# A change to a kernel

A Trainium2 kernel in Tile for eight cores. Each change is traced through the code before it is run; then its result is given, and at the end why.

## The inputs

From the reference program:

~~~python
kernel_name = 'mk_conv_preact_d1_conv_nchw512_d28a3c'
_drawn_inputs = setup_float32
def setup_float32(seed: int = 0):
    np.random.seed(seed)
    _w = jnp.asarray
    def _rec_inputs():
        import jax
        import jax.numpy as jnp
        _gk = jax.random.key(0)
        x = -0.0002928 + 1 * jax.random.normal(jax.random.fold_in(_gk, 1), (4, 512, 64, 32), jnp.float32)
        return x
    x = _rec_inputs()
    def _L0_conv_setup():
        import jax, jax.numpy as jnp
        import numpy as np
        HEADS = 8
        EPS = 1e-05
        def _layernorm(x, gamma, beta):
            mu = jnp.mean(x, axis=-1, keepdims=True)
            var = jnp.var(x, axis=-1, keepdims=True)
            return (x - mu) * jax.lax.rsqrt(var + EPS) * gamma + beta
        key = jax.random.key(0)
        ks = jax.random.split(key, 4)
        dim = 512
        x = jax.random.normal(ks[0], (4, dim, 64, 32), dtype=jnp.float32)
        w_qkv = jax.random.normal(ks[1], (dim, 3 * dim), dtype=jnp.float32) * dim ** (-0.5)
        b_qkv = jnp.zeros((3 * dim,), jnp.float32)
        w_out = jax.random.normal(ks[2], (dim, dim), dtype=jnp.float32) * dim ** (-0.5)
        b_out = jnp.zeros((dim,), jnp.float32)
        gamma1 = jnp.ones((dim,), jnp.float32)
        beta1 = jnp.zeros((dim,), jnp.float32)
        gamma2 = jnp.ones((dim,), jnp.float32)
        beta2 = jnp.zeros((dim,), jnp.float32)
        return {'x': x, 'w_qkv': w_qkv, 'b_qkv': b_qkv, 'w_out': w_out, 'b_out': b_out, 'gamma1': gamma1, 'beta1': beta1, 'gamma2': gamma2, 'beta2': beta2}
    _L0_conv_all = _L0_conv_setup()
    _L0_conv_in = {k: v for k, v in _L0_conv_all.items() if k in ('w_qkv', 'b_qkv', 'w_out', 'b_out', 'gamma1', 'beta1', 'gamma2', 'beta2', )}
    del _L0_conv_all
    return {
        "x": x,
        "L0_conv_w_qkv": _L0_conv_in["w_qkv"],
        "L0_conv_b_qkv": _L0_conv_in["b_qkv"],
        "L0_conv_w_out": _L0_conv_in["w_out"],
        "L0_conv_b_out": _L0_conv_in["b_out"],
        "L0_conv_gamma1": _L0_conv_in["gamma1"],
        "L0_conv_beta1": _L0_conv_in["beta1"],
        "L0_conv_gamma2": _L0_conv_in["gamma2"],
        "L0_conv_beta2": _L0_conv_in["beta2"],
    }
def setup_float32(seed=0):
    import zlib
    import numpy as np
    out = dict(_drawn_inputs(seed))
    spreads = {'L0_conv_b_qkv': (0.0, 0.1),
     'L0_conv_b_out': (0.0, 0.1),
     'L0_conv_gamma1': (1.0, 0.2),
     'L0_conv_beta1': (0.0, 0.1),
     'L0_conv_gamma2': (1.0, 0.2),
     'L0_conv_beta2': (0.0, 0.1)}
    factors = {}
    for name, (base, spread) in spreads.items():
        noise = np.random.default_rng([zlib.crc32(name.encode()), seed]).standard_normal(out[name].shape)
        drawn = base * np.exp(spread * noise) if base else spread * noise
        out[name] = jnp.asarray(drawn.astype(out[name].dtype))
    for name, factor in factors.items():
        out[name] = (out[name] * factor).astype(out[name].dtype)
    return out
def setup_inputs():
    return {k: jnp.asarray(v).astype(jnp.bfloat16) for k, v in setup_float32(0).items()}
~~~

## The kernel

This version passes the check below. Parts that the changes do not touch are left out, as marked.

~~~python
import ml_dtypes
import numpy as np
from concourse import bass, mybir
from concourse.replica_groups import get_cc_xor_peer_info
F32 = mybir.dt.float32
BF16 = mybir.dt.bfloat16
ACT = mybir.ActivationFunctionType
OP = mybir.AluOpType
ENG = mybir.EngineType
C = 512
CT = 4
TOK = 1024
DH = 64
NP = 4
KT = 8
NL = 4
LW = TOK // NL
CHUNKS = [(0, 256), (256, 256), (512, 256), (768, 128), (896, 128)]
NC_ = len(CHUNKS)
LAST = NC_ - 1
OUT = [(256, 1280), (512, 1536), (0, 1792), (768, 1152), (896, 1024)]
GROUPS = [list(range(8))]
SCALE = DH ** -0.5
SAFE_LO = 2.0 ** -60
SAFE_HI = 2.0 ** 60
def input_shard_spec():
    return {"x": (("core_a", "core_b"), None, "hbm", None)}
def kernel(tc, ins, outs):
# ... lines 29 to 32 left out
    with (
        tc.tile_pool(name="const", bufs=1) as cp,
        tc.tile_pool(name="work", bufs=2) as wp,
        tc.tile_pool(name="pt", bufs=12) as ptp,
        tc.tile_pool(name="sc", bufs=3, space=bass.MemoryType.PSUM) as scp,
        tc.tile_pool(name="acc", bufs=1, space=bass.MemoryType.PSUM) as accp,
        tc.tile_pool(name="tmp", bufs=1, space=bass.MemoryType.PSUM) as tmpp,
    ):
        x_sb = cp.tile([128, CT, TOK], BF16, name="x_sb")
        xh = cp.tile([128, CT, TOK], BF16, name="xh")
        res = x_sb
        wraw = cp.tile([128, CT, 3 * C], BF16, name="wraw")
        wg = cp.tile([128, CT, 3 * C], BF16, name="wg")
        woraw = cp.tile([128, CT, C], BF16, name="woraw")
        spare = wraw[:].rearrange("p t f -> p (t f)")
        wo = spare[:, 0:CT * C].rearrange("p (t f) -> p t f", t=CT)
        vecs = cp.tile([28, 128], BF16, name="vecs")
        vt = cp.tile([128, 28], F32, name="vt")
        vtb = cp.tile([128, 28], BF16, name="vtb")
        bvb = cp.tile([128, C], BF16, name="bvb")
        vbias = cp.tile([128, C], BF16, name="vbias")
        qb = cp.tile([128, NP], F32, name="qb")
        cvec = cp.tile([128, CT], F32, name="cvec")
        ident = cp.tile([128, 128], BF16, name="ident")
        ones = cp.tile([128, 512], BF16, name="ones")
        onec = cp.tile([128, 128], BF16, name="onec")
        gmat = cp.tile([128, 128], F32, name="gmat")
        eps = cp.tile([128, 1], F32, name="eps")
        stat = cp.tile([128, CT, 2], F32, name="stat")
        stat_r = cp.tile([128, CT, 2], F32, name="stat_r")
        NZ = sum(2 * NP * w // 128 for _, w in CHUNKS)
        rzs = cp.tile([128, NZ], F32, name="rzs")
        unsafe = cp.tile([1, 1], F32, name="unsafe")
        unsafe_r = cp.tile([1, 8, 1], F32, name="unsafe_r")
        unsafe_n = cp.tile([1, 1], mybir.dt.int32, name="unsafe_n")
        ks = [[cp.tile([128, TOK], BF16, name=f"k{s}_{p}") for p in range(NP)] for s in "or"]
        vs = [[cp.tile([128, KT, 2, DH + 1], BF16, name=f"v{s}_{p}") for p in range(NP)] for s in "or"]
        qs = [cp.tile([128, TOK], BF16, name=f"q_{p}") for p in range(NP)]
        o_sb = [spare[:, 2048 + 4 * q0:2048 + 4 * (q0 + w)].rearrange("p (i f) -> p i f", f=C) for q0, w in CHUNKS]
        allf = [cp.tile([128, 7, CT, w], BF16, name=f"allf{i}") for i, (_, w) in enumerate(CHUNKS[:LAST])]
        allf.append(cp.tile([128, 4, CT, 2, CHUNKS[LAST][1]], BF16, name="allfl"))
        fin = [cp.tile([128, CT, w], BF16, name=f"fin{i}")[:] for i, (_, w) in enumerate(CHUNKS[:LAST])]
# ... lines 75 to 77 left out
        with tc.collective(replica_groups=GROUPS, sems=5 + 2 * NP + 2 * NC_, shared_outs=shared) as cc:
            s_stat, s_k0b, s_n2, s_f2, s_u, *rest = cc.sems
            s_k, s_v, s_n, s_f = rest[:NP], rest[NP:2 * NP], rest[2 * NP:2 * NP + NC_], rest[2 * NP + NC_:]
            def to_sibling(dst, src, sem):
                n = 0
                for arm in tc.SwitchCoreId([ENG.Pool], n=128):
                    peer = get_cc_xor_peer_info(arm.logical, 1)
                    n = peer.peer_dma_mask.bit_count()
                    cc.remote_dma(dst, src, remote_sem=sem, pid=peer.peer_pid,
                                  routing_id=peer.peer_routing_id, dma_engine_mask=peer.peer_dma_mask)
                cc.wait_inc(sem, n, acquire=[dst])
            def far(r):
                return r >= 4
            def arrivals(base, rs):
                return sum(get_cc_xor_peer_info(base + i, i).peer_dma_mask.bit_count() for i in rs)
            def send(arm, dst, src, sem):
                peer = get_cc_xor_peer_info(arm.logical, arm.logical % 8)
                cc.remote_dma(dst, src, remote_sem=sem, pid=peer.peer_pid, routing_id=peer.peer_routing_id,
                              dma_engine_mask=peer.peer_dma_mask)
# ... lines 97 to 103 left out
                    def put_out(i):
                        o = OUT[ci][i % 2]
                        nc.sync.dma_start(out=out_d[i // 2, :, :, o:o + w], in_=allf[ci][:, i - 1] if i else fin[ci])
# ... lines 107 to 111 left out
            def to_rank0_last():
                o, w, dst = OUT[LAST][0], CHUNKS[LAST][1], allf[LAST]
                halves = [(range(2 * h, 2 * h + 2), *sems) for h, sems in enumerate(((s_n[LAST], s_f[LAST]), (s_n2, s_f2)))]
                for arm in tc.SwitchCoreId([ENG.Pool, ENG.SP], n=128):
                    r = arm.logical % 8
                    for ts, near_s, far_s in halves:
                        if r:
                            for t in ts:
                                send(arm, dst[:, r // 2, t, r % 2, :], fin[LAST][:, t], far_s if far(r) else near_s)
                            continue
                        t0, t1 = ts[0], ts[-1] + 1
# ... lines 123 to 129 left out
            for t in (3, 0, 1, 2):
                nc.scalar.dma_start(out=x_sb[:, t, 0:512], in_=x_d[128 * t:128 * (t + 1), 256:768])
            x_t = x_d.rearrange("(t p) q -> p t q", p=128)
            nc.sync.dma_start(out=x_sb[:, :, 512:768], in_=x_t[:, :, bass.ds(half * 768, 256)])
            nc.sync.dma_start(out=x_sb[:, :, 768:896], in_=x_t[:, :, bass.ds((1 - half) * 640 + 128, 128)])
            nc.sync.dma_start(out=x_sb[:, :, 896:1024], in_=x_t[:, :, bass.ds((1 - half) * 896, 128)])
            wq_d = ins["L0_conv_w_qkv"].rearrange("(t p) f -> p t f", p=128)
            def load_w(j, a, b):
                nc.sync.dma_start(out=wraw[:, :, C * j + a:C * j + b], in_=wq_d[:, :, C * j + a:C * j + b])
            def load_vec(i, name, n0=0):
                nc.gpsimd.dma_start(out=vecs[4 * i:4 * i + 4, :], in_=ins["L0_conv_" + name][n0:n0 + C].rearrange("(t p) -> t p", p=128))
            load_w(1, 0, 128)
            load_w(0, 0, 128)
            grp = np.arange(128) // 16
            nc.gpsimd.dma_start(out=ident[:], in_=nc.inline_tensor(np.eye(128).astype(ml_dtypes.bfloat16), name="ident_c")[:])
            load_vec(0, "gamma1")
            load_vec(1, "beta1")
# ... lines 147 to 149 left out
            load_vec(4, "b_out")
            nc.gpsimd.dma_start(out=gmat[:], in_=nc.inline_tensor(((grp[:, None] == grp[None, :]) / 32.0).astype(np.float32), name="gmat_c")[:])
            nc.vector.memset(ones[:], 1.0)
            nc.vector.memset(onec[:], 1.0 / C)
            nc.vector.memset(eps[:], 1e-5)
            for p in range(NP):
                nc.vector.memset(vs[0][p][:, :, :, DH:DH + 1], 1.0)
            gam1, bet1, gam2, bet2, bo, bq = (vt[:, 4 * i:4 * i + 4] for i in range(6))
            bet1b, bet2b = vtb[:, 4:8], vtb[:, 12:16]
            def tmp_ps(shape=(128, 512), dt=F32):
                return tmpp.tile(list(shape), dt, name="tmp")
            def scale_w(j, p0, p1, eng, ts=range(CT)):
                for t in ts:
                    cs = slice(C * j + 128 * p0, C * j + 128 * p1)
                    if eng is nc.scalar:
                        nc.scalar.activation(wg[:, t, cs], wraw[:, t, cs], ACT.Copy, scale=gam1[:, t:t + 1])
                    else:
                        eng.tensor_scalar(wg[:, t, cs], wraw[:, t, cs], gam1[:, t:t + 1], None, OP.mult)
            def warm(n, mv=None):
                ps = accp.tile([128, 512], F32, name="acc")
                for _ in range(n):
                    nc.tensor.matmul(ps[:], ones[:, 0:128], ones[:] if mv is None else mv, start=True, stop=True)
            with tc.manual_schedule(engines={ENG.PE, ENG.Activation, ENG.DVE}):
                bs = wp.tile([128, 3, 4, 6], F32, name="bs", bufs=1)
                junk = xh[:, 0, 0:512]
                part = wp.tile([128, 3, 2], F32, name="part", bufs=1)
                for t in (0, 1, 2):
                    for j in (0, 1):
                        nc.vector.bn_stats(bs[:, t, j, :], x_sb[:, t, 256 * j:256 * (j + 1)])
                for j, cs in enumerate((slice(0, 512), slice(512, 768), slice(768, 1024))):
                    jk = junk[:, 0:cs.stop - cs.start]
                    nc.scalar.activation(jk, x_sb[:, 3, cs], ACT.Copy, scale=1.0 / TOK, accum_out=part[:, j, 0:1])
                    nc.scalar.activation(jk, x_sb[:, 3, cs], ACT.Square, scale=1.0 / 32.0, accum_out=part[:, j, 1:2])
                for t in (0, 1, 2):
                    nc.vector.bn_stats(bs[:, t, 2, :], x_sb[:, t, 512:768])
                for t in (0, 1, 2):
                    if t == 2:
                        nc.vector.tensor_tensor(part[:, 0, :], part[:, 0, :], part[:, 1, :], OP.add)
                        nc.vector.tensor_tensor(stat[:, 3, :], part[:, 0, :], part[:, 2, :], OP.add)
                    nc.vector.bn_stats(bs[:, t, 3, :], x_sb[:, t, 768:1024])
                    nc.vector.bn_aggr(stat[:, t, :], bs[:, t])
                msq = wp.tile([128, 3], F32, name="msq", bufs=1)
                nc.vector.tensor_tensor(msq[:], stat[:, 0:3, 0], stat[:, 0:3, 0], OP.mult)
                nc.vector.tensor_tensor(stat[:, 0:3, 1], stat[:, 0:3, 1], msq[:], OP.add)
                to_sibling(stat_r[:], stat[:], s_stat)
                for dst in (wraw[:, 0, C + 128:C + 129], wraw[:, 0, 2 * C:2 * C + 1], bvb[:, 0:1], wraw[:, 0, 128:129], woraw[:, 0, 0:1]):
                    nc.vector.tensor_copy(dst, stat[:, 0, 0:1])
                load_w(2, 0, C)
                load_w(1, 128, C)
                nc.sync.dma_start(out=bvb[:], in_=ins["L0_conv_b_qkv"][2 * C:3 * C].unsqueeze(0).partition_broadcast(128))
                load_w(0, 128, C)
                nc.sync.dma_start(out=woraw[:], in_=ins["L0_conv_w_out"].rearrange("(t p) f -> p t f", p=128))
                def put_vecs(a, b):
                    pv = tmp_ps((128, 28), BF16)
                    nc.tensor.transpose(pv[:, 0:b], vecs[0:b, :], ident[0:b, 0:b])
                    nc.vector.tensor_copy(vtb[:, a:b], pv[:, a:b])
                    nc.vector.tensor_copy(vt[:, a:b], vtb[:, a:b])
                def prep_bias(p0, p1, ps=None):
                    if ps is None:
                        ps = tmp_ps((128, NP))
                    for m in range(p0, p1):
                        for t in range(CT):
                            nc.tensor.matmul(ps[:, m:m + 1], wraw[:, t, 128 * m:128 * (m + 1)], bet1b[:, t:t + 1], start=t == 0, stop=t == CT - 1)
                    nc.vector.tensor_tensor(qb[:, p0:p1], ps[:, p0:p1], vt[:, 20 + p0:20 + p1], OP.add)
                warm(8, x_sb[:, 3, 0:512])
                put_vecs(0, 24)
                warm(6)
                scale_w(0, 0, 1, nc.scalar)
                scale_w(1, 0, 1, nc.vector)
                scale_w(2, 0, 1, nc.gpsimd)
                prep_bias(0, 1)
                def centre_mm(j):
                    m = scp.tile([128, 1024], F32, name="sc")
                    for t in range(CT):
                        nc.tensor.matmul(m[:, 0:128], onec[:], wg[:, t, C * j:C * j + 128], start=t == 0, stop=t == CT - 1)
                    return m
                def centre(j, m):
                    nc.vector.tensor_tensor(wg[:, :, C * j:C * j + 128], wg[:, :, C * j:C * j + 128],
                                            m[:, 0:128].unsqueeze(1).to_broadcast([128, CT, 128]), OP.subtract)
                k_mean, q_mean = centre_mm(1), centre_mm(0)
                centre(1, k_mean)
                gp = tmp_ps((128, CT, 2))
                for st_, first_ in ((stat, True), (stat_r, False)):
                    nc.tensor.matmul(gp[:].rearrange("p a b -> p (a b)"), gmat[:], st_[:].rearrange("p a b -> p (a b)"), start=first_, stop=not first_)
                gv = wp.tile([128, CT], F32, name="gv", bufs=1)
                ga = cp.tile([128, CT], F32, name="ga")
                gd = cp.tile([128, CT], F32, name="gd")
                nc.scalar.activation(gv[:], gp[:, :, 0], ACT.Square)
                nc.vector.tensor_tensor(gv[:], gp[:, :, 1], gv[:], OP.subtract)
                centre(0, q_mean)
                nc.scalar.activation(ga[:], gv[:], ACT.Ln, bias=eps[:])
                nc.scalar.activation(ga[:], ga[:], ACT.Exp, scale=-0.5)
                nc.vector.scalar_tensor_tensor(gd[:], gp[:, :, 0], -1.0, ga[:], OP.mult, OP.mult)
                ln = {}
                def ln_gt(j, ts):
                    cs = slice(LW * j, LW * (j + 1))
                    if j not in ln:
                        ln[j] = {n: wp.tile([128, CT, LW], BF16, name=n) for n in ("gt", "g2")}
                    for t in ts:
                        nc.vector.tensor_scalar(ln[j]["gt"][:, t, :], x_sb[:, t, cs], ga[:, t:t + 1], gd[:, t:t + 1], OP.mult, OP.add)
                def ln_g2(j, ts):
                    gt, g2 = ln[j]["gt"], ln[j]["g2"]
                    nc.vector.tensor_tensor(g2[:, ts, :], gt[:, ts, :], gt[:, ts, :], OP.mult)
                def ln_sq(j, t):
                    nc.scalar.activation(ln[j]["g2"][:, t, :], x_sb[:, t, LW * j:LW * (j + 1)], ACT.Square, scale=ga[:, t:t + 1], bias=gd[:, t:t + 1])
                def ln_sum(j):
                    d = ln[j]
                    if j < 2:
                        d["sm"], d["sq"] = tmp_ps((128, LW))[:], scp.tile([128, 1024], F32, name="sc")[:, 0:LW]
                    else:
                        ps = tmp_ps((128, 2, LW))
                        d["sm"], d["sq"] = ps[:, 0, :], ps[:, 1, :]
                    for t in (2, 3, 0, 1):
                        nc.tensor.matmul(d["sm"], onec[:], d["gt"][:, t, :], start=t == 2, stop=t == 1)
                    for t in (0, 1, 2, 3):
                        nc.tensor.matmul(d["sq"], onec[:], d["g2"][:, t, :], start=t == 0, stop=t == 3)
                def ln_m2(j):
                    d = ln[j]
                    d["m2"] = wp.tile([128, LW], F32, name="m2")
                    nc.scalar.activation(d["m2"][:], d["sm"], ACT.Square)
                def ln_mu(j):
                    d = ln[j]
                    d["mu"] = wp.tile([128, LW], BF16, name="mu")
                    nc.scalar.activation(d["mu"][:], d["sm"], ACT.Copy)
                def ln_var(j):
                    d = ln[j]
                    nc.vector.tensor_tensor(d["sq"], d["sq"], d["m2"][:], OP.subtract)
                def ln_rstd(j):
                    d = ln[j]
                    d["rr"] = wp.tile([128, LW], BF16, name="rr")
                    nc.scalar.activation(d["sq"], d["sq"], ACT.Ln, bias=eps[:])
                    nc.scalar.activation(d["rr"][:], d["sq"], ACT.Exp, scale=-0.5)
                def kq_mm(j):
                    d = ln[j]
                    d["kq"] = ps = (scp if j == 1 else accp).tile([128, 512], F32, name="sc" if j == 1 else "acc")
                    for i, off in ((0, 0), (1, C)):
                        for t in range(CT):
                            nc.tensor.matmul(ps[:, LW * i:LW * (i + 1)], wg[:, t, off:off + 128], d["gt"][:, t, :], start=t == 0, stop=t == CT - 1)
                def kq_evac(j):
                    ps, rr = ln[j]["kq"], ln[j]["rr"]
                    cs = slice(LW * j, LW * (j + 1))
                    nc.vector.tensor_tensor(qs[0][:, cs], ps[:, 0:LW], rr[:], OP.mult)
                    nc.vector.tensor_scalar(qs[0][:, cs], qs[0][:, cs], qb[:, 0:1], None, OP.add)
                    nc.vector.tensor_tensor(ks[0][0][:, cs], ps[:, LW:2 * LW], rr[:], OP.mult)
                    if j % 2 == 1:
                        h = slice(512 * (j // 2), 512 * (j // 2) + 512)
                        to_sibling(ks[1][0][:, h], ks[0][0][:, h], s_k[0] if j == 1 else s_k0b)
                def ln_xh(j):
                    d = ln.pop(j)
                    xc = wp.tile([128, CT, LW], BF16, name="xc")
                    nc.vector.tensor_tensor(xc[:], d["gt"][:], d["mu"][:].unsqueeze(1).to_broadcast([128, CT, LW]), OP.subtract)
                    for t in range(CT):
                        nc.gpsimd.tensor_tensor(xh[:, t, LW * j:LW * (j + 1)], xc[:, t, :], d["rr"][:], OP.mult)
                def k_piece(p, j, also=None):
                    cs = slice(LW * j, LW * (j + 1))
                    ps = tmp_ps((128, LW + NP))
                    for t in range(CT):
                        nc.tensor.matmul(ps[:, 0:LW], wg[:, t, C + 128 * p:C + 128 * (p + 1)], xh[:, t, cs], start=t == 0, stop=t == CT - 1)
                    if also:
                        also(ps[:, LW:LW + NP])
                    nc.vector.tensor_copy(ks[0][p][:, cs], ps[:, 0:LW])
                    if j == NL - 1:
                        to_sibling(ks[1][p][:], ks[0][p][:], s_k[p])
                def q_piece(p, j):
                    cs = slice(LW * j, LW * (j + 1))
                    ps = tmp_ps((128, LW))
                    for t in range(CT):
                        nc.tensor.matmul(ps[:], wg[:, t, 128 * p:128 * (p + 1)], xh[:, t, cs], start=t == 0, stop=t == CT - 1)
                    nc.vector.tensor_scalar(qs[p][:, cs], ps[:], qb[:, p:p + 1], None, OP.add)
                def v_piece(p, j):
                    ps = tmp_ps((128, 2, 2, DH))
                    for i in range(2):
                        tt = 2 * j + i
                        for t in range(CT):
                            nc.tensor.matmul(ps[:, i].rearrange("p h d -> p (h d)"), xh[:, t, 128 * tt:128 * (tt + 1)],
                                             wg[:, t, 2 * C + 128 * p:2 * C + 128 * (p + 1)], start=t == 0, stop=t == CT - 1)
                    for i in range(2):
                        nc.vector.tensor_tensor(vs[0][p][:, 2 * j + i, :, 0:DH], ps[:, i],
                                                vbias[:, 128 * p:128 * (p + 1)].rearrange("p (h d) -> p h d", h=2), OP.add)
                    if j == NL - 1:
                        to_sibling(vs[1][p][:], vs[0][p][:], s_v[p])
                def nunits(c):
                    return 16 * CHUNKS[c][1] // 512
                accs = {}
                hs = [cp.tile([128, w // 128, NP, 6], F32, name=f"hs{c}") for c, (_, w) in enumerate(CHUNKS)]
                pts = {}
                def tiles_of(c, u):
                    n = 512 // CHUNKS[c][1]
                    s, k0 = divmod(n * u, KT)
                    return s, range(k0, k0 + n)
                def qk(n):
                    c, p, u = n
                    q0, w = CHUNKS[c]
                    s, kts = tiles_of(c, u)
                    ps = scp.tile([128, 1024], F32, name="sc")
                    for i, kt in enumerate(kts):
                        for hh in range(2):
                            rows = slice(64 * hh, 64 * hh + 64)
                            nc.tensor.matmul(ps[:, 512 * hh + w * i:512 * hh + w * (i + 1)], ks[s][p][rows, 128 * kt:128 * (kt + 1)],
                                             qs[p][rows, q0:q0 + w], start=True, stop=True)
                    pt = ptp.tile([128, 2, 512], BF16, name="pt")
                    nc.scalar.activation(pt[:].rearrange("p h k -> p (h k)"), ps[:], ACT.Exp, scale=SCALE)
                    pts[n] = pt
                def pv_(n):
# ... lines 354 to 358 left out
                    if u == 0:
                        accs[c, p] = accp.tile([128, nq, 2, DH + 1], F32, name="acc")
# ... lines 361 to 376 left out
                def find_unsafe():
                    low = wp.tile([128, NZ], F32, name="low", bufs=1)
                    good = wp.tile([128, 1], BF16, name="good", bufs=1)
                    nc.vector.tensor_single_scalar(low[:], rzs[:], SAFE_LO, OP.is_ge)
                    nc.vector.scalar_tensor_tensor(low[:], rzs[:], SAFE_HI, low[:], OP.is_le, OP.mult, accum_out=good[:])
                    ps = tmp_ps((1, 1))
                    nc.tensor.matmul(ps[:], ones[:, 0:1], good[:], start=True, stop=True)
                    nc.vector.tensor_scalar(unsafe[:], ps[:], -1.0, 128.0 * NZ, OP.mult, OP.add)
                    n = cc.remote_dma_broadcast_einops(unsafe_r[:], unsafe[:], remote_sem=s_u, repeat="R p f -> S p R f")
                    cc.wait_inc(s_u, n, acquire=[unsafe_r[:]])
                def finish_chunk(c):
# ... lines 388 to 390 left out
                    on = wp.tile([128, nq, C], BF16, name="on")
                    onT = wp.tile([128, CT, w], BF16, name="onT")
                    mv = wp.tile([128, nq, 2], F32, name="mv")
                    rs = wp.tile([128, nq], F32, name="rs")
                    def stats():
                        for i in range(nq):
                            nc.vector.bn_aggr(mv[:, i, :], hs[c][:, i])
                    def norm():
                        nc.scalar.activation(rs[:], mv[:, :, 1], ACT.Ln, bias=eps[:])
                        nc.scalar.activation(rs[:], rs[:], ACT.Exp, scale=-0.5)
                        for i in range(nq):
                            nc.vector.tensor_scalar(on[:, i, :], osb[:, i, :], mv[:, i, 0:1], rs[:, i:i + 1], OP.subtract, OP.mult)
                    def tr():
                        tp = tmp_ps((128, CT, w), BF16)
                        for i in range(nq):
                            for t in range(CT):
                                nc.tensor.transpose(tp[:, t, 128 * i:128 * (i + 1)], on[:, i, 128 * t:128 * (t + 1)], ident[:])
                        nc.vector.tensor_copy(onT[:], tp[:])
                    def proj(ct0, n):
                        ps = tmp_ps((128, n, w))
                        for i in range(n):
                            for t in range(CT):
                                nc.tensor.matmul(ps[:, i, :], wo[:, t, 128 * (ct0 + i):128 * (ct0 + i + 1)], onT[:, t, :], start=t == 0, stop=t == CT - 1)
                        nc.vector.tensor_tensor(fin[c][:, ct0:ct0 + n, :], ps[:], res[:, ct0:ct0 + n, q0:q0 + w], OP.add)
                        if ct0 + n == CT:
                            to_rank0(c)
                    def tail():
                        stats()
                        warm(5)
                        norm()
                        find_unsafe()
                        ps = scp.tile([128, 1024], F32, name="sc")
                        tp = scp.tile([128, CT, w], BF16, name="sc")
                        for t in range(CT):
                            nc.tensor.transpose(tp[:, t, :], on[:, 0, 128 * t:128 * (t + 1)], ident[:])
                        for h in range(2):
                            nc.vector.tensor_copy(onT[:, 2 * h:2 * h + 2, :], tp[:, 2 * h:2 * h + 2, :])
                        for h in range(2):
                            for t in range(CT):
                                for i in range(2):
                                    ct = 2 * h + i
                                    nc.tensor.matmul(ps[:, 512 * h + w * i:512 * h + w * (i + 1)], wo[:, t, 128 * ct:128 * (ct + 1)], onT[:, t, :],
                                                     start=t == 0 and i == 0, stop=t == CT - 1, skip_group_check=True)
                        for h in range(2):
                            ts = slice(2 * h, 2 * h + 2)
                            nc.vector.tensor_tensor(fin[c][:, ts], ps[:, 512 * h:512 * h + 2 * w].rearrange("p (t q) -> p t q", t=2),
                                                    res[:, ts, q0:q0 + w], OP.add)
                        to_rank0_last()
                    if c == LAST:
                        return [tail]
                    n = 1 if w == 256 else 2
                    return [stats, norm, tr] + [lambda ct=ct: proj(ct, n) for ct in range(0, CT, n)]
                def prep_wo(t):
                    nc.vector.tensor_scalar(wo[:, t, :], woraw[:, t, :], gam2[:, t:t + 1], None, OP.mult)
                def prep_cvec(ps):
                    for m in range(CT):
                        for t in range(CT):
                            nc.tensor.matmul(ps[:, m:m + 1], woraw[:, t, 128 * m:128 * (m + 1)], bet2b[:, t:t + 1], start=t == 0, stop=t == CT - 1)
                    nc.vector.tensor_tensor(cvec[:], ps, bo, OP.add)
                    nc.vector.tensor_tensor(cvec[:], cvec[:], bet1, OP.add)
                def prep_res(t, j):
                    cs = slice(LW * j, LW * (j + 1))
                    xg = wp.tile([128, LW], BF16, name="xg")
                    nc.gpsimd.tensor_scalar(xg[:], xh[:, t, cs], gam1[:, t:t + 1], cvec[:, t:t + 1], OP.mult, OP.add)
                    nc.gpsimd.tensor_tensor(res[:, t, cs], xg[:], x_sb[:, t, cs], OP.add)
                def prep_vbias():
                    ps = tmp_ps()
                    for t in range(CT):
                        nc.tensor.matmul(ps[:], bet1b[:, t:t + 1].to_broadcast([128, 128]), wraw[:, t, 2 * C:3 * C], start=t == 0, stop=t == CT - 1)
                    nc.vector.tensor_tensor(vbias[:], ps[:], bvb[:], OP.add)
                ln_gt(0, (2, 3, 0, 1))
                for t in range(2):
                    ln_sq(0, t)
                ln_g2(0, slice(2, 4))
                warm(6)
                ln_sum(0)
                ln_m2(0)
                kq_mm(0)
                ln_gt(1, (2, 3))
                ln_sq(1, 0)
                ln_var(0)
                ln_rstd(0)
                ln_mu(0)
                ln_sq(1, 1)
                ln_gt(1, (0, 1))
                ln_g2(1, slice(2, 4))
                ln_sum(1)
                ln_m2(1)
                ln_mu(1)
                kq_mm(1)
                kq_evac(0)
                ln_var(1)
                ln_rstd(1)
                ln_xh(0)
                qk((0, 0, 0))
                kq_evac(1)
                qk((1, 0, 0))
                qk((0, 0, 1))
                qk((1, 0, 1))
                scale_w(1, 1, NP, nc.gpsimd, (0, 1))
                ln_gt(2, range(CT))
                ln_g2(2, slice(0, 4))
                ln_xh(1)
                ln_sum(2)
                ln_m2(2)
                ln_mu(2)
                kq_mm(2)
                ln_var(2)
                ln_rstd(2)
                ln_gt(3, range(CT))
                scale_w(1, 1, NP, nc.gpsimd, (2, 3))
                kq_evac(2)
                qk((2, 0, 0))
                qk((0, 0, 2))
                ln_g2(3, slice(0, 4))
                ln_xh(2)
                prep_vbias()
                qk((1, 0, 2))
                ln_sum(3)
                ln_m2(3)
                ln_mu(3)
                kq_mm(3)
                ln_var(3)
                ln_rstd(3)
                qk((2, 0, 1))
                kq_evac(3)
                ln_xh(3)
                v_piece(0, 0)
                qk((2, 0, 2))
                v_piece(0, 1)
                v_piece(0, 2)
                v_piece(0, 3)
                head = [(0, 0, 0), (0, 0, 1), (1, 0, 0), (1, 0, 1), (0, 0, 2), (1, 0, 2), (2, 0, 0), (2, 0, 1), (2, 0, 2)]
                order = [(0, 0, 3), (1, 0, 3), (2, 0, 3)] + [(c, 0, u) for c in range(3) for u in range(4, 8)]
                order += [(c, p, u) for p in range(1, NP) for c in range(3) for u in range(8)]
                order += [(c, p, u) for c in (3, 4) for p in range(NP) for u in range(4)]
                pv_order = [(c, p, u) for p in range(NP) for c in range(3) for u in range(8)]
                pv_order += [(c, p, u) for c in (3, 4) for p in range(NP) for u in range(4)]
                nb = (len(order) + 1) // 2
                done = set(head)
                fill = {}
                first = {}
                load = {}
                def put(j, f, cost=1):
                    while load.get(j, 0) + cost > 1:
                        j += 1
                    load[j] = load.get(j, 0) + cost
                    fill.setdefault(j, []).append(f)
                    return j
                for i in range(4):
                    put(i, lambda i=i: scale_w(2, 1, NP, nc.vector, (i,)), 0)
                    put(i + 2, lambda i=i: scale_w(0, 1, NP, nc.vector, (i,)), 0)
                also = {(1, 1): lambda ps: prep_bias(1, NP, ps), (2, 3): prep_cvec}
                for p in range(1, NP):
                    b = 8 + 12 * (p - 1)
                    seq = [lambda i=i, p=p: k_piece(p, i, also.get((p, i))) for i in range(NL)]
                    seq += [lambda i=i, p=p: v_piece(p, i) for i in range(NL)]
                    seq.insert(5, lambda p=p: q_piece(p, 0))
                    start, step = (0, 0.8) if p == 1 else (b - 10, 10 / 9)
                    for i, f in enumerate(seq):
                        put(int(start + step * i), f)
                    for i in range(1, 3):
                        put(b + 4 * i - 3, lambda i=i, p=p: q_piece(p, i))
                for t in range(CT):
                    put(19 + t, lambda t=t: prep_wo(t), 0)
                for i in range(CT * NL):
                    put(20 + i, lambda i=i: prep_res(i % CT, i // CT), 0)
                for p in range(NP):
                    put(32 + p, lambda p=p: q_piece(p, 3))
                k = 0
                for j in range(nb + 40):
                    if k == len(pv_order) and j >= nb and not fill and not first:
                        break
                    avail = set(done)
                    for f in first.pop(j, []):
                        f()
                    for n in order[2 * j:2 * j + 2]:
                        qk(n)
                        done.add(n)
                    fs = fill.pop(j, [])
                    for f in fs:
                        f()
                    lag = len(done) - k
                    m = 3 if lag > 4 and (load.get(j, 0) == 0 or j > nb - 8) else 2
                    ended = False
                    for _ in range(m):
                        if not ended and k < len(pv_order) and pv_order[k] in (avail if j < nb else done):
                            c, p, u = pv_order[k]
                            pv_(pv_order[k])
                            k += 1
                            ended = u == nunits(c) - 1
                            if p == NP - 1 and u == nunits(c) - 1:
                                if c < NC_ - 1:
                                    st_, nm, tr, *pj = finish_chunk(c)
                                    st_()
                                    first.setdefault(j + 2, []).append(nm)
                                    jj = put(j + 3, tr, 0.9)
                                    for g in pj:
                                        jj = put(jj + 1, g)
                                else:
                                    for g in finish_chunk(c):
                                        g()
                with nc.allow_low_precision("count of rows"):
                    nc.vector.tensor_reduce(unsafe_n[:], unsafe_r[:].rearrange("p r f -> p (r f)"), mybir.AxisListType.X, OP.add)
        def attend_shifted(at):
            cols = bass.ds(at, 128)
            qt = wp.tile([128, NP, 128], BF16, name="xc")
            o = wp.tile([128, C], BF16, name="gt")
            for p in range(NP):
                mx = wp.tile([128, 2, 2], F32, name="mx")
                nm = wp.tile([128, 2], BF16, name="nm")
                row = wp.tile([1, 256], BF16, name="row")
                nc.vector.tensor_copy(qt[:, p, :], qs[p][:, cols])
                for hh in range(2):
                    rows = slice(64 * hh, 64 * hh + 64)
                    for s in range(2):
                        ps = scp.tile([128, 1024], F32, name="sc")
                        for i in range(2):
                            nc.tensor.matmul(ps[:, 512 * i:512 * (i + 1)], qt[rows, p, :], ks[s][p][rows, 512 * i:512 * (i + 1)], start=True, stop=True)
                        nc.vector.reduce_max(mx[:, hh, s:s + 1], ps[:], axis=mybir.AxisListType.X)
                nc.vector.tensor_tensor(mx[:, :, 0], mx[:, :, 0], mx[:, :, 1], OP.max)
                nc.vector.tensor_scalar(nm[:], mx[:, :, 0], -1.0, None, OP.mult)
                ps = tmp_ps((1, 256))
                for hh in range(2):
                    nc.tensor.matmul(ps[:, 128 * hh:128 * (hh + 1)], nm[:, hh:hh + 1], ident[:], start=True, stop=True)
                nc.vector.tensor_copy(row[:], ps[:])
                acc = accp.tile([128, 2, DH + 1], F32, name="acc")
                for u in range(4):
                    s, k0 = divmod(4 * u, KT)
                    ps = scp.tile([128, 1024], F32, name="sc")
                    for hh in range(2):
                        rows = slice(64 * hh, 64 * hh + 64)
                        for i in range(4):
                            dst = ps[:, 512 * hh + 128 * i:512 * hh + 128 * (i + 1)]
                            nc.tensor.matmul(dst, ks[s][p][rows, 128 * (k0 + i):128 * (k0 + i + 1)], qt[rows, p, :], start=True, stop=False)
                            nc.tensor.matmul(dst, ones[0:1, 0:128], row[:, 128 * hh:128 * (hh + 1)], start=False, stop=True)
                    pt = ptp.tile([128, 2, 512], BF16, name="pt")
# ... lines 628 to 632 left out
                rz = wp.tile([128, 2, 1], F32, name="rz")
# ... lines 634 to 636 left out
            bs = wp.tile([128, 6], F32, name="bs2", bufs=4)
            mv = wp.tile([128, 2], F32, name="mv")
            rs = wp.tile([128, 1], F32, name="rs")
            on = wp.tile([128, C], BF16, name="on")
            onT = wp.tile([128, CT, 128], BF16, name="onT")
# ... lines 642 to 687 left out
~~~

## The check

Each version is built for the chip and then run in the instruction-level simulator with its race detector on. The run must end, and the outputs must be finite and agree with the reference within bounds. A version can fail by a data race, a semaphore race, a deadlock, NaN or inf, wrong values, a read of memory that it has not written, or a refusal by the build. The simulator fills memory that was never written with NaN and refuses most reads of bytes that still belong to an earlier tile. Tile gives a tile its slot at its first write; tiles of one tag take their slots in the order in which the code first writes them, while other ready work may be reordered; a deadlock over slots is found when the kernel is built.

## Change 1, to the kernel above

~~~diff
--- before.py
+++ after.py
@@ -183,15 +183,19 @@
                 for t in (0, 1, 2):
                     nc.vector.bn_stats(bs[:, t, 2, :], x_sb[:, t, 512:768])
                 for t in (0, 1, 2):
-                    if t == 2:
-                        nc.vector.tensor_tensor(part[:, 0, :], part[:, 0, :], part[:, 1, :], OP.add)
-                        nc.vector.tensor_tensor(stat[:, 3, :], part[:, 0, :], part[:, 2, :], OP.add)
                     nc.vector.bn_stats(bs[:, t, 3, :], x_sb[:, t, 768:1024])
+                nc.vector.tensor_tensor(part[:, 0, :], part[:, 0, :], part[:, 1, :], OP.add)
+                for t in (0, 1, 2):
                     nc.vector.bn_aggr(stat[:, t, :], bs[:, t])
+                nc.vector.tensor_tensor(stat[:, 3, :], part[:, 0, :], part[:, 2, :], OP.add)
                 msq = wp.tile([128, 3], F32, name="msq", bufs=1)
                 nc.vector.tensor_tensor(msq[:], stat[:, 0:3, 0], stat[:, 0:3, 0], OP.mult)
                 nc.vector.tensor_tensor(stat[:, 0:3, 1], stat[:, 0:3, 1], msq[:], OP.add)
                 to_sibling(stat_r[:], stat[:], s_stat)
+                warm(10, x_sb[:, 2, 0:512])
+                pv = tmp_ps((128, 28), BF16)
+                nc.tensor.transpose(pv[:, 0:24], vecs[0:24, :], ident[0:24, 0:24])
+                nc.vector.tensor_copy(vtb[:, 0:24], pv[:, 0:24])
                 for dst in (wraw[:, 0, C + 128:C + 129], wraw[:, 0, 2 * C:2 * C + 1], bvb[:, 0:1], wraw[:, 0, 128:129], woraw[:, 0, 0:1]):
                     nc.vector.tensor_copy(dst, stat[:, 0, 0:1])
                 load_w(2, 0, C)
@@ -199,11 +203,7 @@
                 nc.sync.dma_start(out=bvb[:], in_=ins["L0_conv_b_qkv"][2 * C:3 * C].unsqueeze(0).partition_broadcast(128))
                 load_w(0, 128, C)
                 nc.sync.dma_start(out=woraw[:], in_=ins["L0_conv_w_out"].rearrange("(t p) f -> p t f", p=128))
-                def put_vecs(a, b):
-                    pv = tmp_ps((128, 28), BF16)
-                    nc.tensor.transpose(pv[:, 0:b], vecs[0:b, :], ident[0:b, 0:b])
-                    nc.vector.tensor_copy(vtb[:, a:b], pv[:, a:b])
-                    nc.vector.tensor_copy(vt[:, a:b], vtb[:, a:b])
+                nc.vector.tensor_copy(vt[:, 0:24], vtb[:, 0:24])
                 def prep_bias(p0, p1, ps=None):
                     if ps is None:
                         ps = tmp_ps((128, NP))
@@ -211,12 +211,10 @@
                         for t in range(CT):
                             nc.tensor.matmul(ps[:, m:m + 1], wraw[:, t, 128 * m:128 * (m + 1)], bet1b[:, t:t + 1], start=t == 0, stop=t == CT - 1)
                     nc.vector.tensor_tensor(qb[:, p0:p1], ps[:, p0:p1], vt[:, 20 + p0:20 + p1], OP.add)
-                warm(8, x_sb[:, 3, 0:512])
-                put_vecs(0, 24)
-                warm(6)
-                scale_w(0, 0, 1, nc.scalar)
+                warm(4)
+                scale_w(0, 0, 1, nc.scalar, (0, 1))
                 scale_w(1, 0, 1, nc.vector)
-                scale_w(2, 0, 1, nc.gpsimd)
+                scale_w(0, 0, 1, nc.vector, (2, 3))
                 prep_bias(0, 1)
                 def centre_mm(j):
                     m = scp.tile([128, 1024], F32, name="sc")
@@ -226,11 +224,12 @@
                 def centre(j, m):
                     nc.vector.tensor_tensor(wg[:, :, C * j:C * j + 128], wg[:, :, C * j:C * j + 128],
                                             m[:, 0:128].unsqueeze(1).to_broadcast([128, CT, 128]), OP.subtract)
+                gp = tmp_ps((128, CT, 2))
+                nc.tensor.matmul(gp[:].rearrange("p a b -> p (a b)"), gmat[:], stat[:].rearrange("p a b -> p (a b)"), start=True, stop=False)
                 k_mean, q_mean = centre_mm(1), centre_mm(0)
+                warm(1)
+                nc.tensor.matmul(gp[:].rearrange("p a b -> p (a b)"), gmat[:], stat_r[:].rearrange("p a b -> p (a b)"), start=False, stop=True)
                 centre(1, k_mean)
-                gp = tmp_ps((128, CT, 2))
-                for st_, first_ in ((stat, True), (stat_r, False)):
-                    nc.tensor.matmul(gp[:].rearrange("p a b -> p (a b)"), gmat[:], st_[:].rearrange("p a b -> p (a b)"), start=first_, stop=not first_)
                 gv = wp.tile([128, CT], F32, name="gv", bufs=1)
                 ga = cp.tile([128, CT], F32, name="ga")
                 gd = cp.tile([128, CT], F32, name="gd")
@@ -241,16 +240,21 @@
                 nc.scalar.activation(ga[:], ga[:], ACT.Exp, scale=-0.5)
                 nc.vector.scalar_tensor_tensor(gd[:], gp[:, :, 0], -1.0, ga[:], OP.mult, OP.mult)
                 ln = {}
+                def ln_tile(j, n):
+                    d = ln.setdefault(j, {})
+                    if n not in d:
+                        d[n] = wp.tile([128, CT, LW], BF16, name=n, bufs=2 if n == "gt" else 3)
                 def ln_gt(j, ts):
                     cs = slice(LW * j, LW * (j + 1))
-                    if j not in ln:
-                        ln[j] = {n: wp.tile([128, CT, LW], BF16, name=n) for n in ("gt", "g2")}
+                    ln_tile(j, "gt")
                     for t in ts:
                         nc.vector.tensor_scalar(ln[j]["gt"][:, t, :], x_sb[:, t, cs], ga[:, t:t + 1], gd[:, t:t + 1], OP.mult, OP.add)
                 def ln_g2(j, ts):
+                    ln_tile(j, "g2")
                     gt, g2 = ln[j]["gt"], ln[j]["g2"]
                     nc.vector.tensor_tensor(g2[:, ts, :], gt[:, ts, :], gt[:, ts, :], OP.mult)
                 def ln_sq(j, t):
+                    ln_tile(j, "g2")
                     nc.scalar.activation(ln[j]["g2"][:, t, :], x_sb[:, t, LW * j:LW * (j + 1)], ACT.Square, scale=ga[:, t:t + 1], bias=gd[:, t:t + 1])
                 def ln_sum(j):
                     d = ln[j]
@@ -464,6 +468,7 @@
                 ln_g2(0, slice(2, 4))
                 warm(6)
                 ln_sum(0)
+                ln_sq(2, 0)
                 ln_m2(0)
                 kq_mm(0)
                 ln_gt(1, (2, 3))
@@ -471,9 +476,8 @@
                 ln_var(0)
                 ln_rstd(0)
                 ln_mu(0)
-                ln_sq(1, 1)
                 ln_gt(1, (0, 1))
-                ln_g2(1, slice(2, 4))
+                ln_g2(1, slice(1, 4))
                 ln_sum(1)
                 ln_m2(1)
                 ln_mu(1)
@@ -481,45 +485,43 @@
                 kq_evac(0)
                 ln_var(1)
                 ln_rstd(1)
+                ln_sq(2, 1)
+                qk((0, 0, 0))
                 ln_xh(0)
-                qk((0, 0, 0))
                 kq_evac(1)
                 qk((1, 0, 0))
                 qk((0, 0, 1))
-                qk((1, 0, 1))
-                scale_w(1, 1, NP, nc.gpsimd, (0, 1))
                 ln_gt(2, range(CT))
-                ln_g2(2, slice(0, 4))
+                ln_g2(2, slice(2, 4))
                 ln_xh(1)
                 ln_sum(2)
                 ln_m2(2)
                 ln_mu(2)
+                qk((1, 0, 1))
                 kq_mm(2)
                 ln_var(2)
                 ln_rstd(2)
                 ln_gt(3, range(CT))
-                scale_w(1, 1, NP, nc.gpsimd, (2, 3))
                 kq_evac(2)
                 qk((2, 0, 0))
-                qk((0, 0, 2))
                 ln_g2(3, slice(0, 4))
-                ln_xh(2)
-                prep_vbias()
-                qk((1, 0, 2))
                 ln_sum(3)
                 ln_m2(3)
                 ln_mu(3)
+                qk((0, 0, 2))
+                ln_xh(2)
                 kq_mm(3)
                 ln_var(3)
+                qk((1, 0, 2))
                 ln_rstd(3)
                 qk((2, 0, 1))
+                prep_vbias()
                 kq_evac(3)
                 ln_xh(3)
                 v_piece(0, 0)
                 qk((2, 0, 2))
                 v_piece(0, 1)
-                v_piece(0, 2)
-                v_piece(0, 3)
+                scale_w(1, 1, NP, nc.gpsimd)
                 head = [(0, 0, 0), (0, 0, 1), (1, 0, 0), (1, 0, 1), (0, 0, 2), (1, 0, 2), (2, 0, 0), (2, 0, 1), (2, 0, 2)]
                 order = [(0, 0, 3), (1, 0, 3), (2, 0, 3)] + [(c, 0, u) for c in range(3) for u in range(4, 8)]
                 order += [(c, p, u) for p in range(1, NP) for c in range(3) for u in range(8)]
@@ -540,6 +542,8 @@
                 for i in range(4):
                     put(i, lambda i=i: scale_w(2, 1, NP, nc.vector, (i,)), 0)
                     put(i + 2, lambda i=i: scale_w(0, 1, NP, nc.vector, (i,)), 0)
+                put(0, lambda: v_piece(0, 2))
+                put(1, lambda: v_piece(0, 3))
                 also = {(1, 1): lambda ps: prep_bias(1, NP, ps), (2, 3): prep_cvec}
                 for p in range(1, NP):
                     b = 8 + 12 * (p - 1)
~~~

### Trace

1. The hunks, in the diff's order.
 - Statistics: the two `part` adds leave the `t == 2` branch; the `bn_stats` and `bn_aggr` loops are split. Touches `part`, `stat`, `bs`.
 - After `to_sibling(stat_r...)`: `warm(10, x_sb[:, 2, 0:512])` (tag "acc"), a `pv` tile (tag "tmp"), a transpose and a copy to `vtb`.
 - `put_vecs` goes; its `vt` copy remains.
 - Weights: `scale_w(0, 0, 1, ...)` is divided between scalar (t 0, 1) and vector (t 2, 3); `scale_w(2, 0, 1, nc.gpsimd)` is removed; `warm(8...)` and `warm(6)` become `warm(4)`.
 - `gp` is allocated earlier; its two matmuls are separated by `centre_mm` and `warm(1)`.
 - `ln_tile`: "gt" has 2 bufs, "g2" has 3.
 - Head sequence: `ln_sq(2, 0)` and `ln_sq(2, 1)` are added, `ln_sq(1, 1)` goes, `ln_g2` slices change, several `qk`, `ln_xh`, `prep_vbias` calls move.
 - `scale_w(1, 1, NP, nc.gpsimd)` is now one call after `v_piece(0, 1)`; `v_piece(0, 2)` and `(0, 3)` become `put` items.

2. Statistics. Does `stat` have all its columns before the send? `stat[:, t, :]` for t = 0, 1, 2 comes from `bn_aggr(stat[:, t, :], bs[:, t])` after all four `bs[:, t, j, :]`. `stat[:, 3, :]` comes from `part[:, 0, :]` plus `part[:, 2, :]`, after the first add put part 1 into part 0. All precede `to_sibling`. The sums are the same as before.

3. The `vecs` transpose. `pv` is [128, 28] BF16; columns 0:24 are written by the transpose and 0:24 are read. The source `vecs[0:24, :]` and `ident` are loaded by gpsimd DMAs traced earlier. `vt[:, 0:24]` is filled from `vtb` before `prep_bias` reads `vt[:, 20:21]` and before `scale_w` reads `gam1`. The removed `put_vecs` took no other wait with it. Closed by `nc.vector.tensor_copy(vt[:, 0:24], vtb[:, 0:24])`.

4. `gp` in the "tmp" pool with one slot. The slot order is `pv`, the `prep_bias` tile, `gp`, then `ln_sum(0)`. `prep_bias` is read out to `qb` on the vector engine before `centre(1, k_mean)`, so `gp` can take its slot. Between the start matmul (`stat`) and the stop matmul (`stat_r`) only "sc" and "acc" tiles are written. Could their `start=True` clear the bits of `gp`? The Trainium skill says a first matmul clears bits over its own 2 KiB bank, and live PSUM tiles are padded to separate banks. `gp`'s partial sum survives.

5. `ln_tile` slots. First writes of "g2": j = 0 (`ln_sq(0, 0)`), j = 2 (`ln_sq(2, 0)`), j = 1 (`ln_sq(1, 0)`), then j = 3. The fourth needs the slot of j = 0, whose last reader `ln_sum(0)` is far earlier. "gt": j = 2 reuses j = 0 after `ln_xh(0)`, and that call stands before `ln_gt(2, ...)`; j = 3 reuses j = 1 after `ln_xh(1)`, which stands before `ln_gt(3, ...)`. No cycle.

6. Is every `g2` column written before `ln_sum`? For j = 1: `ln_sq(1, 0)` gives t = 0, `ln_g2(1, slice(1, 4))` gives 1, 2, 3. `gt` t = 1 exists because `ln_gt(1, (0, 1))` is above it. For j = 2: `ln_sq(2, 0)`, `ln_sq(2, 1)`, then `slice(2, 4)`. For j = 3: `slice(0, 4)`. Complete.

7. "tmp" and "acc" in the head. `ln_sum(2)`'s tile is last touched by `ln_rstd(2)`, before `ln_sum(3)`. `ln_sum(3)`'s tile is last touched by `ln_rstd(3)`, and `prep_vbias()` now follows that. `kq_mm(2)` needs `kq_evac(0)`, `kq_mm(3)` needs `kq_evac(2)`; both stand earlier. The moved `ln_xh(2)` still precedes the reuse of its data: `mu` and `rr` of j = 3 take the slots of j = 1, freed by `ln_xh(1)`.

8. `qk` inputs. `qk((0, 0, 0))` reads q columns 0:256 and key tiles 0, 1, given by `kq_evac(0)`. `qk((1, 0, 0))` reads q 256:512, after `kq_evac(1)`. `qk((0, 0, 2))` reads key tiles 4, 5 (columns 512:768), after `kq_evac(2)`. `qk((2, 0, 0))` likewise. All hold.

9. Space. "g2" grows by 2048 bytes. Printed SBUF tiles, with 32-byte rounding: const without a separate last `fin` 157696, "pt" 24576, "work" about 29792; together about 212064 against about 212,800 (about 208 KiB). The printed lines leave about 750 bytes. Lines 75 to 77, which must supply `fin[LAST]`, and parts of `pv_`, `finish_chunk` and `attend_shifted` are left out, so the total cannot be completed. `allfl` has an eighth slot that could hold `fin[LAST]`, but that line is not shown. The risk stays open.

10. The removed `scale_w(2, 0, 1, nc.gpsimd)`. Who now writes the V columns of head pair 0? `scale_w(j, p0, p1, ...)` writes `wg[:, t, C*j + 128*p0 : C*j + 128*p1]`. The calls in the new version are:
 - `scale_w(0, 0, 1, nc.scalar, (0, 1))` and `scale_w(0, 0, 1, nc.vector, (2, 3))`: columns 0:128.
 - `scale_w(1, 0, 1, nc.vector)`: 512:640.
 - `scale_w(1, 1, NP, nc.gpsimd)`: 640:1024.
 - `put(i, ... scale_w(2, 1, NP, nc.vector, (i,)), 0)`: 1152:1536.
 - `put(i + 2, ... scale_w(0, 1, NP, nc.vector, (i,)), 0)`: 128:512.
 Columns 1024:1152 are in none. `centre(j, m)` is called for j = 1 and 0 only, so it covers 512:640 and 0:128. `spare` and `wo` alias `wraw`, not `wg`.

11. Who reads them? `v_piece(0, 0)` has p = 0, so its moving operand is `wg[:, t, 2 * C + 128 * p:2 * C + 128 * (p + 1)]` = `wg[:, t, 1024:1152]`, for t = 0..3, i = 0, 1. That is eight matmuls over bytes without a printed writer. `v_piece(0, 1)`, `(0, 2)` and `(0, 3)` read the same columns. `wg` is a const tile with one slot and its own bytes, so no earlier tile filled it; the left-out lines 147 to 149 stand among the vector loads, before `scale_w` is even defined. The memory holds the simulator's NaN fill. Left to run, NaN would enter `vs[0][0]`, its sibling copy and every accumulator of pair 0.

12. The rest, briefly. `scale_w(1, 1, NP, nc.gpsimd)` stands before any `k_piece`. `v_piece(0, 2)` lands in slot 0 and `v_piece(0, 3)` in slot 1, each ahead of the `pv_` calls of that slot: slot 0 offers units 0 and 1 (key tiles 0 to 3), slot 1 units 2 and 3 (tiles 4 to 7). The sibling send still follows `v_piece(0, 3)`. Ordering there is sound.

13. Weighing. The fault of steps 10 and 11 is certain on every schedule, because no order of the printed instructions writes columns 1024:1152 of `wg`. It is met at the first matmul of `v_piece(0, 0)`. NaN in outputs would be its consequence, reached only after the unwritten read. The open space total is the main rival, as it would stop the build earlier. The forecast is a read of memory that was never written.

Verdict before the run: it reads memory that it has not written, or goes out of bounds (chance of passing: 3 in 100).

### Result

The version read memory that it had not written, or went out of bounds.

~~~text
concourse.bass_interp.WorkerFailure: Worker process crashed during simulation: 1 (exit code 1), 2 (exit code 1), 3 (exit code 1), 4 (exit code 1), 5 (exit code 1), 6 (exit code 1), 7 (exit code 1), 8 (exit code 1)
Worker 1 raised RuntimeError: Attempt to read data for sbuf tensor wg_115 (id: 9) accessed memory that's uninitialized
(The other workers' errors are in this exception's `raised`, and on stderr.)
~~~

## Trying a fix

Steps 10 and 11: `wg_115` is `wg`, whose columns 1024:1152 lack a writer; restore `scale_w(2, 0, 1, nc.gpsimd)`. Another unwritten read follows: the two new cost-1 `put` items push `q_piece(1, 0)` to slot 7, after that slot's `qk((0, 1, 0))`, and `q_piece(1, 1)` to slot 11, after `qk((1, 1, 0))`.

~~~diff
--- before.py
+++ after.py
@@ -216,4 +216,5 @@
                 scale_w(1, 0, 1, nc.vector)
                 scale_w(0, 0, 1, nc.vector, (2, 3))
+                scale_w(2, 0, 1, nc.gpsimd)
                 prep_bias(0, 1)
                 def centre_mm(j):
@@ -543,6 +544,6 @@
                     put(i, lambda i=i: scale_w(2, 1, NP, nc.vector, (i,)), 0)
                     put(i + 2, lambda i=i: scale_w(0, 1, NP, nc.vector, (i,)), 0)
-                put(0, lambda: v_piece(0, 2))
-                put(1, lambda: v_piece(0, 3))
+                put(0, lambda: v_piece(0, 2), 0)
+                put(1, lambda: v_piece(0, 3), 0)
                 also = {(1, 1): lambda ps: prep_bias(1, NP, ps), (2, 3): prep_cvec}
                 for p in range(1, NP):
~~~

All V weight columns now have a writer. Cost 0 keeps `v_piece(0, 2)` and `v_piece(0, 3)` in slots 0 and 1, while `q_piece(1, 0)` and `q_piece(1, 1)` return to slots 5 and 9, before their readers in slots 7 and 11. No tile is added, and the failing version already passed the build, so space is settled. The reordered head and the left-out lines remain the risk, since the simulation stopped before the later slots. Chance of passing: 88 in 100.

The patched version passed the check.

The pass confirms that the two hunks together give a version that the check accepts; neither was run alone, and the patched version was not run on a chip. The writer is restored, which cures the fault. It gives up taking that Pool scaling out of the head, and the limit of one cost-1 piece in slots 0 and 1. The scaling could also stand anywhere between the copy that fills `vt[:, 0:24]`, which comes after `load_w(2, 0, C)`, and `v_piece(0, 0)`.

## Why change 1 failed

The deciding rule is the check's: a matmul's read of SBUF bytes that nothing has written stops the run. Before the change, the Pool scaling filled these V columns ahead of every `v_piece`.

For the second fault the rule is the slot loop's: it calls `qk` before the fills of the same slot, so a fill whose output that slot's `qk` reads has to land in an earlier slot; the `pv_` calls come after the fills and may use a fill of their own slot. The old table did that.

A chip would be harmed: by the code, V of head pair 0 would be built from leftover bytes (not run).

The trace in hindsight. Steps 10 and 11 decided it, and they hold.

Step 12 is false in "Ordering there is sound". It followed the two added `put` items only to the V tiles, and not to the p = 1 pieces that they push to later slots. No run showed that second fault by itself; it rests on the recount of the slots.

Step 9's doubt is settled: the build produced a program that ran, so space sufficed. Step 3 leaned on left-out lines 147 to 149 for some rows of `vecs`, and step 11 placed those lines by their surroundings.

To carry over. When a change drops or splits calls that each fill a column range, list the ranges still written against every range read. When it adds items to a slot scheduler, recompute where the displaced producers land against the first consumer in each slot.
